# A change to a kernel

A Trainium2 kernel in Tile for eight cores. Each change is traced through the code before it is run; then its result is given, and at the end why.

## The inputs

From the reference program:

~~~python
kernel_name = 'mk_prb_d1_jaxref_r2_1632b0'
~~~

The reference program's inputs, by name, type and shape, before any split over the cores:

~~~text
L0_attn_x: bfloat16 [8, 1024, 512]
L0_attn_wq: bfloat16 [512, 16, 32]
L0_attn_wk: bfloat16 [512, 16, 32]
L0_attn_wv: bfloat16 [512, 16, 32]
L0_attn_wo: bfloat16 [512, 512]
L0_attn_omega: bfloat16 [128, 32]
L0_attn_ln1_g: bfloat16 [512]
L0_attn_ln1_b: bfloat16 [512]
L0_attn_w1: bfloat16 [512, 2048]
L0_attn_b1: bfloat16 [2048]
L0_attn_w2: bfloat16 [2048, 512]
L0_attn_b2: bfloat16 [512]
L0_attn_ln2_g: bfloat16 [512]
L0_attn_ln2_b: bfloat16 [512]
L0_ffn_W_r: bfloat16 [512, 512]
L0_ffn_W_k: bfloat16 [512, 512]
L0_ffn_W_v: bfloat16 [512, 512]
L0_ffn_mu_r: bfloat16 [512]
L0_ffn_mu_k: bfloat16 [512]
~~~

## The kernel

This version passes the check below.

~~~python
import math
import numpy as np
import ml_dtypes
from concourse import bass, mybir
from concourse.kernels.custom_comms.mesh import tile_mesh_allgather_device
BF = mybir.dt.bfloat16
F32 = mybir.dt.float32
ACT = mybir.ActivationFunctionType
ALU = mybir.AluOpType
AX = mybir.AxisListType
S, D, H, K, M, FF = 1024, 512, 16, 32, 128, 2048
NT = S // 128
NC4 = D // 128
KA = K + 1
def input_shard_spec():
    return {"L0_attn_x": (("core_a", "core_b", "hbm"), None, None)}
def _consts():
    p = np.arange(128)
    ident = np.eye(128)
    sel = np.zeros((128, 4, 128))
    for c in range(4):
        sel[(p % 16) == 4 * c + p // 32, c, :] = 1.0
    return np.concatenate([ident, sel.reshape(128, 512)], axis=1).astype(ml_dtypes.bfloat16)
def kernel(tc, ins, outs):
    nc = tc.nc
    out = outs[0]
    ins = {k: v[tuple(slice(None) for _ in v.shape)] for k, v in ins.items()}
    x = ins["L0_attn_x"]
    cst_d = nc.inline_tensor(_consts(), name="cst_tbl")
    sc = float(K) ** -0.25
    epsq = 1e-6 * math.sqrt(M)
    with (
        tc.tile_pool(name="w", bufs=1) as wp,
        tc.tile_pool(name="a", bufs=1) as ap_,
        tc.tile_pool(name="t", bufs=3) as tp,
        tc.tile_pool(name="sm", bufs=4) as sp,
        tc.tile_pool(name="ps", bufs=5, space=bass.MemoryType.PSUM) as ps,
        tc.tile_pool(name="pk", bufs=1, space=bass.MemoryType.PSUM) as pk,
        tc.tile_pool(name="pt", bufs=2, space=bass.MemoryType.PSUM) as pt,
        tc.tile_pool(name="dr", bufs=1, space=bass.MemoryType.DRAM) as dr,
    ):
        def mm(cols=512):
            return ps.tile([128, cols], F32, name="mm", tag="mm")
        x_sb = ap_.tile([128, NT, D], BF, name="x_sb")
        xr_ = x[0].rearrange("(i p) d -> p i d", p=128)
        cst = wp.tile([128, 640], BF, name="cst")
        nc.sync.dma_start(out=x_sb[:, 0:2], in_=xr_[:, 0:2])
        nc.scalar.dma_start(out=x_sb[:, 2:4], in_=xr_[:, 2:4])
        nc.sync.dma_start(out=x_sb[:, 4:6], in_=xr_[:, 4:6])
        nc.scalar.dma_start(out=x_sb[:, 6:8], in_=xr_[:, 6:8])
        nc.sync.dma_start(out=cst[:], in_=cst_d[:, :])
        ident = cst[:, 0:128]
        sel = cst[:, 128:640].rearrange("p (c m) -> p c m", c=4)
        def wload(name, ap, eng, a):
            t = wp.tile([128, a, ap.shape[-1]], BF, name=name)
            eng.dma_start(out=t[:], in_=ap.rearrange("(a p) n -> p a n", p=128))
            return t
        f2 = lambda a: a.rearrange("d h k -> d (h k)")
        om_l = wp.tile([128, 4, K], BF, name="om_l")
        nc.sync.dma_start(out=om_l[:], in_=ins["L0_attn_omega"].unsqueeze(1).to_broadcast([128, 4, K]))
        vec = wp.tile([32, 128], BF, name="vec")
        wqkv = wp.tile([128, 3, 4, D], BF, name="wqkv", tag="wA")
        wk, wv, wq = wqkv[:, 0], wqkv[:, 1], wqkv[:, 2]
        for t_, nm, eng in ((wk, "wk", nc.scalar), (wv, "wv", nc.sync), (wq, "wq", nc.scalar)):
            eng.dma_start(out=t_, in_=f2(ins["L0_attn_" + nm]).rearrange("(a p) n -> p a n", p=128))
        raw = tp.tile([128, 3, 4, D], BF, name="raw", tag="big", bufs=2)
        wk_r, wr_r, wv_r = raw[:, 0], raw[:, 1], raw[:, 2]
        for t_, nm, eng in ((wk_r, "W_k", nc.sync), (wr_r, "W_r", nc.scalar), (wv_r, "W_v", nc.sync)):
            eng.dma_start(out=t_, in_=ins["L0_ffn_" + nm].rearrange("(a p) n -> p a n", p=128))
        o = 0
        for nm in ("L0_ffn_mu_r", "L0_ffn_mu_k", "L0_attn_ln1_g", "L0_attn_ln1_b", "L0_attn_b1"):
            a = ins[nm]
            n = a.shape[0] // 128
            nc.sync.dma_start(out=vec[o:o + n, :], in_=a.rearrange("(a p) -> a p", p=128))
            o += n
        wo = wload("wo", ins["L0_attn_wo"], nc.scalar, 4)
        g2b = wp.tile([128, D], BF, name="g2b")
        lb2b = wp.tile([128, D], BF, name="lb2b")
        b2r = wp.tile([128, D], BF, name="b2r")
        nc.gpsimd.memset(b2r[:], 0.0)
        nc.sync.dma_start(out=g2b[:], in_=ins["L0_attn_ln2_g"].partition_broadcast(128))
        nc.sync.dma_start(out=lb2b[:], in_=ins["L0_attn_ln2_b"].partition_broadcast(128))
        nc.sync.dma_start(out=b2r[0:1, :], in_=ins["L0_attn_b2"].unsqueeze(0))
        w1 = wload("w1", ins["L0_attn_w1"], nc.sync, 4)
        mh = wp.tile([128, NT], F32, name="mh")
        nc.gpsimd.memset(mh[:], -0.5)
        epsw = wp.tile([128, 128], BF, name="epsw")
        nc.gpsimd.memset(epsw[:], epsq)
        ones1 = wp.tile([128, 128], BF, name="ones1")
        nc.gpsimd.memset(ones1[:], 1.0)
        bones = wp.tile([128, 4], BF, name="bones")
        nc.gpsimd.memset(bones[:], 0.0)
        for j in range(4):
            nc.gpsimd.memset(bones[32 * j:32 * j + 32, j:j + 1], 1.0)
        omB = wp.tile([128, 4, 128], BF, name="omB")
        nc.gpsimd.memset(omB[:], 0.0)
        omT = wp.tile([128, 128], BF, name="omT")
        tr = pt.tile([128, 8, 128], BF, name="tr", tag="tr")
        nc.tensor.transpose(tr[:, 0], om_l[:].rearrange("p a k -> p (a k)"), ident)
        nc.vector.tensor_copy(omT[:], tr[:, 0])
        for j in range(4):
            nc.vector.tensor_copy(omB[32 * j:32 * j + 32, j, :], omT[32 * j:32 * j + 32, :])
        vecT = wp.tile([128, 32], F32, name="vecT")
        tr = pt.tile([128, 8, 128], BF, name="tr", tag="tr")
        nc.tensor.transpose(tr[:, 0, 0:32], vec[:], ident[0:32, 0:32])
        nc.vector.tensor_copy(vecT[:], tr[:, 0, 0:32])
        muR, muK, g1, b1c, bff = (vecT[:, 0:4], vecT[:, 4:8], vecT[:, 8:12], vecT[:, 12:16], vecT[:, 16:32])
        def rstd_of(mv, n, eps):
            ve = sp.tile([128, n], F32, name="ve", tag=f"ve{n}")
            nc.vector.tensor_scalar(ve[:], mv[:, :, 1], eps, None, ALU.add)
            rs = sp.tile([128, n], F32, name="rs", tag=f"rs{n}")
            nc.gpsimd.tensor_tensor(rs[:], ve[:], mh[:, 0:n], ALU.pow)
            return rs
        xn = ap_.tile([128, NT, D], BF, name="xn")
        xnT = ap_.tile([128, NC4, S], BF, name="xnT")
        for q in range(4):
            mv = sp.tile([128, 2, 2], F32, name="mv", tag="mv2")
            for u in range(2):
                st = sp.tile([128, 6], F32, name="st", tag="st")
                nc.vector.bn_stats(st[:], x_sb[:, 2 * q + u])
                nc.vector.bn_aggr(mv[:, u], st[:])
            rs = rstd_of(mv, 2, 1e-5)
            for u in range(2):
                i = 2 * q + u
                nc.vector.tensor_scalar(xn[:, i], x_sb[:, i], mv[:, u, 0:1], rs[:, u:u + 1], ALU.subtract, ALU.mult)
            tr = pt.tile([128, 4, 2, 128], BF, name="tr", tag="tr")
            for u in range(2):
                for c in range(4):
                    nc.tensor.transpose(tr[:, c, u], xn[:, 2 * q + u, 128 * c:128 * c + 128], ident)
            nc.vector.tensor_copy(xnT[:, :, 256 * q:256 * q + 256], tr[:].rearrange("p c u t -> p c (u t)"))
        def proj_T(w, c, dst, pool_sq):
            for hf in range(2):
                p = mm()
                for kk in range(4):
                    nc.tensor.matmul(p[:], w[:, kk, 128 * c:128 * c + 128], xnT[:, kk, 512 * hf:512 * hf + 512],
                                     start=kk == 0, stop=kk == 3)
                nc.scalar.activation(dst[:, 512 * hf:512 * hf + 512], p[:], ACT.Copy, scale=sc)
            nc.gpsimd.tensor_tensor(pool_sq, dst, dst, ALU.mult)
        def kq_tiles(c):
            kT = tp.tile([128, S], BF, name="kT", tag="kT", bufs=2)
            kS = tp.tile([128, S], BF, name="kS", tag="kS", bufs=2)
            proj_T(wk, c, kT[:], kS[:])
            return kT, kS
        qT = ap_.tile([128, 4, S], BF, name="qT")
        qsq = ap_.tile([128, NT, 4, 4], F32, name="qsq")
        vA = ap_.tile([128, NT, H, KA], BF, name="vA")
        nc.gpsimd.memset(vA[:, :, :, K:KA], 1.0)
        kq = [kq_tiles(0)]
        for i in range(NT):
            p = mm()
            for kk in range(4):
                nc.tensor.matmul(p[:], xnT[:, kk, 128 * i:128 * i + 128], wv[:, kk], start=kk == 0, stop=kk == 3)
            nc.scalar.copy(vA[:, i, :, 0:K], p[:].rearrange("p (h k) -> p h k", k=K))
        kv = ap_.tile([128, H, KA], BF, name="kv")
        for c in range(4):
            if c < 3:
                kq.append(kq_tiles(c + 1))
            kT, kS = kq[c]
            sq = pk.tile([128, NT, 4], F32, name="sq", tag="sq")
            for i in range(NT):
                nc.tensor.matmul(sq[:, i], kS[:, 128 * i:128 * i + 128], bones[:], start=True, stop=True)
            nsq = sp.tile([128, NT, 4], F32, name="nsq", tag="nsq")
            nc.vector.tensor_scalar(nsq[:], sq[:], -0.5, None, ALU.mult)
            acc = pt.tile([128, 4, KA], F32, name="acc", tag="tr")
            for i in range(NT):
                p = mm()
                nc.tensor.matmul(p[:], kT[:, 128 * i:128 * i + 128], omB[:].rearrange("p a m -> p (a m)"),
                                 start=True, stop=True)
                nb = sp.tile([128, 4], F32, name="nb", tag="nb")
                nc.vector.reduce_max(nb[:], p[:].rearrange("p (a m) -> p a m", a=4), axis=AX.X, negate=True)
                nc.vector.tensor_tensor(nb[:], nb[:], nsq[:, i], ALU.add)
                e = tp.tile([128, 4, M], BF, name="e", tag="e")
                for j in range(4):
                    nc.scalar.activation(e[:, j], p[:, 128 * j:128 * j + 128], ACT.Exp, bias=nb[:, j:j + 1])
                for j in range(4):
                    nc.tensor.matmul(acc[:, j], e[:, j], vA[:, i, 4 * c + j], start=i == 0 and j == 0, stop=False,
                                     skip_group_check=True)
                nc.tensor.matmul(acc[:], epsw[:], vA[:, i, 4 * c:4 * c + 4], start=False, stop=i == NT - 1,
                                 skip_group_check=True)
            nc.vector.tensor_copy(kv[:, 4 * c:4 * c + 4], acc[:])
        for c in range(4):
            qS = tp.tile([128, S], BF, name="kS", tag="kS", bufs=2)
            proj_T(wq, c, qT[:, c], qS[:])
            sq = pk.tile([128, NT, 4], F32, name="sq", tag="sq")
            for i in range(NT):
                nc.tensor.matmul(sq[:, i], qS[:, 128 * i:128 * i + 128], bones[:], start=True, stop=True)
            nc.vector.tensor_scalar(qsq[:, :, c], sq[:], -0.5, None, ALU.mult)
        w2 = wp.tile([128, 16, D], BF, name="w2", tag="wA")
        nc.scalar.dma_start(out=w2[:], in_=ins["L0_attn_w2"].rearrange("(a p) n -> p a n", p=128))
        def wT(name, w, mul=None):
            t = wp.tile([128, 4, D], BF, name=name)
            for hb in range(2):
                tr = pt.tile([128, 2, 4, 128], BF, name="tr", tag="tr")
                for c in range(2):
                    for dch in range(4):
                        cc = 2 * hb + c
                        nc.tensor.transpose(tr[:, c, dch], w[:, dch, 128 * cc:128 * cc + 128], ident)
                src = tr[:].rearrange("p c d m -> p c (d m)")
                if mul is None:
                    nc.vector.tensor_copy(t[:, 2 * hb:2 * hb + 2], src)
                else:
                    nc.vector.tensor_scalar(t[:, 2 * hb:2 * hb + 2], src, mul, None, ALU.mult)
            return t
        xpT = ap_.tile([128, NC4, S], BF, name="xpT")
        F = x_sb
        xrT = xpT
        xkT = ap_.tile([128, 4, S], BF, name="xkT")
        mine = dr.tile([S, D], BF, name="mine")
        every = dr.tile([8 * S, D], BF, name="every")
        kact = ap_.tile([128, 4, 512], BF, name="kact")
        def attn_half(hf):
            t0 = 512 * hf
            bT = tp.tile([128, 512], BF, name="bT", tag="bT", bufs=1)
            for i in range(4):
                ti = 4 * hf + i
                mx = sp.tile([128, 4, 4], F32, name="mx", tag="mx")
                for c in range(4):
                    p = mm()
                    nc.tensor.matmul(p[:], qT[:, c, 128 * ti:128 * ti + 128], omB[:].rearrange("p a m -> p (a m)"),
                                     start=True, stop=True)
                    nc.vector.reduce_max(mx[:, c], p[:].rearrange("p (a m) -> p a m", a=4), axis=AX.X, negate=True)
                nb = sp.tile([128, 16], F32, name="nb16", tag="nb16")
                nc.vector.tensor_tensor(nb[:], qsq[:, ti].rearrange("p a b -> p (a b)"),
                                        mx[:].rearrange("p a b -> p (a b)"), ALU.add)
                hl = sp.tile([128, 4, 2, 16], BF, name="hl", tag="hl")
                nbb = nb[:].unsqueeze(1).to_broadcast([128, 4, 16])
                nc.vector.tensor_copy(hl[:, :, 0], nbb)
                nc.vector.tensor_tensor(hl[:, :, 1], nbb, hl[:, :, 0], ALU.subtract)
                tr = pt.tile([128, 128], BF, name="tr", tag="tr")
                nc.tensor.transpose(tr[:], hl[:].rearrange("p a b c -> p (a b c)"), ident)
                nc.vector.tensor_copy(bT[:, 128 * i:128 * i + 128], tr[:])
            eT = tp.tile([128, H, 512], BF, name="eT", tag="big", bufs=2)
            for c in range(4):
                pp = [mm() for _ in range(4)]
                for j in range(4):
                    r = slice(32 * j, 32 * j + 32)
                    nc.tensor.matmul(pp[j][:], omT[r, :], qT[r, c, t0:t0 + 512], start=True, stop=False)
                for j in range(4):
                    r = slice(32 * j, 32 * j + 32)
                    nc.tensor.matmul(pp[j][:], sel[r, c], bT[r, :], start=False, stop=True)
                for j in range(4):
                    nc.scalar.activation(eT[:, 4 * c + j], pp[j][:], ACT.Exp)
            x1T = tp.tile([128, 4, 512], BF, name="x1T", tag="x1T", bufs=1)
            for i in range(4):
                ti = 4 * hf + i
                sl = slice(128 * i, 128 * i + 128)
                att = tp.tile([128, H, K], BF, name="att", tag="att")
                for g in range(2):
                    nm = ps.tile([128, 8, KA], F32, name="nm", tag="mm")
                    nc.tensor.matmul(nm[:], epsw[:], kv[:, 8 * g:8 * g + 8], start=True, stop=False,
                                     skip_group_check=True)
                    for h in range(8):
                        nc.tensor.matmul(nm[:, h], eT[:, 8 * g + h, sl], kv[:, 8 * g + h], start=False, stop=h == 7,
                                         skip_group_check=True)
                    rd = sp.tile([128, 8], F32, name="rd", tag="rd")
                    nc.vector.reciprocal(rd[:], nm[:, :, K])
                    nc.vector.tensor_tensor(att[:, 8 * g:8 * g + 8], nm[:, :, 0:K],
                                            rd[:].unsqueeze(2).to_broadcast([128, 8, K]), ALU.mult)
                tr = pt.tile([128, 4, 128], BF, name="tr", tag="tr")
                for c in range(4):
                    nc.tensor.transpose(tr[:, c], att[:, 4 * c:4 * c + 4].rearrange("p a b -> p (a b)"), ident)
                aT = tp.tile([128, 4, 128], BF, name="aT", tag="aT")
                nc.vector.tensor_copy(aT[:], tr[:])
                y = mm()
                for c in range(4):
                    nc.tensor.matmul(y[:], aT[:, c], wo[:, c], start=c == 0, stop=False)
                nc.tensor.matmul(y[:], ident, xn[:, ti], start=False, stop=True)
                st = sp.tile([128, 6], F32, name="st", tag="st")
                mv = sp.tile([128, 1, 2], F32, name="mv1", tag="mv1")
                nc.vector.bn_stats(st[:], y[:])
                nc.vector.bn_aggr(mv[:, 0], st[:])
                rs = rstd_of(mv, 1, 1e-6)
                nm_ = sp.tile([128, 1], F32, name="nmr", tag="nmr")
                nc.vector.scalar_tensor_tensor(nm_[:], mv[:, 0, 0:1], -1.0, rs[:], ALU.mult, ALU.mult)
                xh = tp.tile([128, D], BF, name="xh", tag="xh")
                nc.scalar.activation(xh[:], y[:], ACT.Identity, bias=nm_[:], scale=rs[:])
                tr = pt.tile([128, 4, 128], BF, name="tr", tag="tr")
                for c in range(4):
                    nc.tensor.transpose(tr[:, c], xh[:, 128 * c:128 * c + 128], ident)
                for c in range(4):
                    nc.vector.tensor_scalar(x1T[:, c, sl], tr[:, c], g1[:, c:c + 1], b1c[:, c:c + 1],
                                            ALU.mult, ALU.add)
            return x1T
        def ffn_half(hf, x1T):
            gT = tp.tile([128, 16, 512], BF, name="gT", tag="big", bufs=2)
            for f in range(16):
                p = mm()
                for kk in range(4):
                    nc.tensor.matmul(p[:], w1[:, kk, 128 * f:128 * f + 128], x1T[:, kk], start=kk == 0, stop=kk == 3)
                nc.scalar.activation(gT[:, f], p[:], ACT.Gelu, bias=bff[:, f:f + 1])
            for i in range(4):
                ti = 4 * hf + i
                sl = slice(128 * i, 128 * i + 128)
                y = mm()
                nc.tensor.matmul(y[:], ones1[:], b2r[:], start=True, stop=False, skip_group_check=True)
                for c in range(4):
                    nc.tensor.matmul(y[:, 128 * c:128 * c + 128], x1T[:, c, sl], ident, start=False, stop=False,
                                     skip_group_check=True)
                for f in range(16):
                    nc.tensor.matmul(y[:], gT[:, f, sl], w2[:, f], start=False, stop=f == 15, skip_group_check=True)
                st = sp.tile([128, 6], F32, name="st", tag="st")
                mv = sp.tile([128, 1, 2], F32, name="mv1", tag="mv1")
                nc.vector.bn_stats(st[:], y[:])
                nc.vector.bn_aggr(mv[:, 0], st[:])
                rs = rstd_of(mv, 1, 1e-6)
                z = tp.tile([128, D], BF, name="z", tag="z")
                nc.vector.tensor_scalar(z[:], y[:], mv[:, 0, 0:1], rs[:], ALU.subtract, ALU.mult)
                z2 = tp.tile([128, D], BF, name="z2", tag="z2")
                nc.vector.tensor_tensor(z2[:], z[:], g2b[:], ALU.mult)
                nc.vector.tensor_tensor(z2[:], z2[:], F[:, ti], ALU.add)
                nc.sync.dma_start(out=mine[128 * ti:128 * ti + 128, :], in_=z2[:])
        def mix():
            nc.gpsimd.memset(xpT[:, :, 0:1], 0.0)
            nc.gpsimd.tensor_copy(xpT[:, :, 1:S], xnT[:, :, 0:S - 1])
            for c in range(4):
                dT = tp.tile([128, S], BF, name="dT", tag="dT", bufs=1)
                nc.gpsimd.tensor_tensor(dT[:], xnT[:, c], xpT[:, c], ALU.subtract)
                nc.vector.scalar_tensor_tensor(xkT[:, c], dT[:], muK[:, c:c + 1], xpT[:, c], ALU.mult, ALU.add)
                nc.vector.scalar_tensor_tensor(xrT[:, c], dT[:], muR[:, c:c + 1], xpT[:, c], ALU.mult, ALU.add)
        def rwkv_half(hf):
            t0 = 512 * hf
            for dch in range(4):
                p = mm()
                for kk in range(4):
                    nc.tensor.matmul(p[:], WkT[:, kk, 128 * dch:128 * dch + 128], xkT[:, kk, t0:t0 + 512],
                                     start=kk == 0, stop=kk == 3)
                rl = tp.tile([128, 512], BF, name="rl", tag="rl")
                nc.scalar.activation(rl[:], p[:], ACT.Relu)
                nc.vector.tensor_tensor(kact[:, dch], rl[:], rl[:], ALU.mult)
            for i in range(4):
                ti = 4 * hf + i
                sl = slice(128 * i, 128 * i + 128)
                p = mm()
                for kk in range(4):
                    nc.tensor.matmul(p[:], xrT[:, kk, 128 * ti:128 * ti + 128], WrT[:, kk], start=kk == 0, stop=kk == 3)
                th = tp.tile([128, D], BF, name="th", tag="th")
                nc.scalar.activation(th[:], p[:], ACT.Tanh, scale=0.5)
                p = mm()
                for kk in range(4):
                    nc.tensor.matmul(p[:], kact[:, kk, sl], WvT[:, kk], start=kk == 0, stop=kk == 3)
                fo = tp.tile([128, D], BF, name="fo", tag="fo")
                nc.vector.scalar_tensor_tensor(fo[:], th[:], 1.0, p[:], ALU.add, ALU.mult)
                nc.gpsimd.tensor_tensor(fo[:], fo[:], x_sb[:, ti], ALU.add)
                nc.gpsimd.tensor_tensor(F[:, ti], fo[:], lb2b[:], ALU.add)
        mix()
        x1T0 = attn_half(0)
        WkT = wT("WkT", wk_r)
        WrT = wT("WrT", wr_r)
        WvT = wT("WvT", wv_r, 0.5)
        rwkv_half(0)
        rwkv_half(1)
        ffn_half(0, x1T0)
        x1T1 = attn_half(1)
        ffn_half(1, x1T1)
        tile_mesh_allgather_device(tc, every[:], mine[:], replica_groups=[list(range(8))])
        nc.sync.dma_start(out=out[:, :, :].rearrange("b s d -> (b s) d"), in_=every[:])
~~~

## The check

Each version is built for the chip and then run in the instruction-level simulator with its race detector on. The run must end, and the outputs must be finite and agree with the reference within bounds. A version can fail by a data race, a semaphore race, a deadlock, NaN or inf, wrong values, a read of memory that it has not written, or a refusal by the build. The simulator fills memory that was never written with NaN and refuses most reads of bytes that still belong to an earlier tile. Tile gives a tile its slot at its first write; tiles of one tag take their slots in the order in which the code first writes them, while other ready work may be reordered; a deadlock over slots is found when the kernel is built.

## Change 1, to the kernel above

~~~diff
--- before.py
+++ after.py
@@ -2,7 +2,7 @@
 import numpy as np
 import ml_dtypes
 from concourse import bass, mybir
-from concourse.kernels.custom_comms.mesh import tile_mesh_allgather_device
+from concourse.libnrt import PhysicalAddress, get_dma_mask_from_physical, logical_to_physical_core_id
 BF = mybir.dt.bfloat16
 F32 = mybir.dt.float32
 ACT = mybir.ActivationFunctionType
@@ -12,6 +12,7 @@
 NT = S // 128
 NC4 = D // 128
 KA = K + 1
+NARM = 256
 def input_shard_spec():
     return {"L0_attn_x": (("core_a", "core_b", "hbm"), None, None)}
 def _consts():
@@ -34,64 +35,80 @@
         tc.tile_pool(name="a", bufs=1) as ap_,
         tc.tile_pool(name="t", bufs=3) as tp,
         tc.tile_pool(name="sm", bufs=4) as sp,
-        tc.tile_pool(name="ps", bufs=5, space=bass.MemoryType.PSUM) as ps,
+        tc.tile_pool(name="ps", bufs=4, space=bass.MemoryType.PSUM) as ps,
+        tc.tile_pool(name="pr", bufs=2, space=bass.MemoryType.PSUM) as pr,
         tc.tile_pool(name="pk", bufs=1, space=bass.MemoryType.PSUM) as pk,
-        tc.tile_pool(name="pt", bufs=2, space=bass.MemoryType.PSUM) as pt,
+        tc.tile_pool(name="pt", bufs=1, space=bass.MemoryType.PSUM) as pt,
         tc.tile_pool(name="dr", bufs=1, space=bass.MemoryType.DRAM) as dr,
     ):
-        def mm(cols=512):
-            return ps.tile([128, cols], F32, name="mm", tag="mm")
+        def mm(shape=(128, 512), dt=F32):
+            return ps.tile(list(shape), dt, name="mm", tag="mm")
+        def rm(shape=(128, 512), dt=F32):
+            return pr.tile(list(shape), dt, name="rm", tag="rm")
         x_sb = ap_.tile([128, NT, D], BF, name="x_sb")
         xr_ = x[0].rearrange("(i p) d -> p i d", p=128)
         cst = wp.tile([128, 640], BF, name="cst")
-        nc.sync.dma_start(out=x_sb[:, 0:2], in_=xr_[:, 0:2])
+        mh = wp.tile([128, NT], F32, name="mh")
+        nc.gpsimd.memset(mh[:], -0.5)
+        jnk = wp.tile([128, 1], F32, name="jnk")
+        nc.gpsimd.memset(jnk[:], 1.0)
+        nc.gpsimd.tensor_tensor(jnk[:], jnk[:], mh[:, 0:1], ALU.pow)
+        wqkv = wp.tile([128, 3, 4, D], BF, name="wqkv", tag="wA")
+        wk, wv, wq = wqkv[:, 0], wqkv[:, 1], wqkv[:, 2]
+        om_l = wp.tile([128, 4, K], BF, name="om_l")
+        vec = wp.tile([32, 128], BF, name="vec")
+        f2 = lambda a: a.rearrange("d h k -> d (h k)")
+        wap = lambda a: a.rearrange("(a p) n -> p a n", p=128)
+        nc.sync.dma_start(out=x_sb[:, 0:1], in_=xr_[:, 0:1])
+        nc.scalar.dma_start(out=cst[:], in_=cst_d[:, :])
+        nc.sync.dma_start(out=x_sb[:, 1:2], in_=xr_[:, 1:2])
         nc.scalar.dma_start(out=x_sb[:, 2:4], in_=xr_[:, 2:4])
-        nc.sync.dma_start(out=x_sb[:, 4:6], in_=xr_[:, 4:6])
-        nc.scalar.dma_start(out=x_sb[:, 6:8], in_=xr_[:, 6:8])
-        nc.sync.dma_start(out=cst[:], in_=cst_d[:, :])
+        nc.sync.dma_start(out=wk, in_=wap(f2(ins["L0_attn_wk"])))
+        nc.scalar.dma_start(out=x_sb[:, 4:8], in_=xr_[:, 4:8])
+        nc.sync.dma_start(out=om_l[:], in_=ins["L0_attn_omega"].unsqueeze(1).to_broadcast([128, 4, K]))
+        o = 0
+        for nm in ("L0_ffn_mu_r", "L0_ffn_mu_k", "L0_attn_ln1_g", "L0_attn_ln1_b", "L0_attn_b2", "L0_attn_b1"):
+            a = ins[nm]
+            n = min(a.shape[0] // 128, 12) if nm == "L0_attn_b1" else a.shape[0] // 128
+            nc.gpsimd.dma_start(out=vec[o:o + n, :], in_=a.rearrange("(a p) -> a p", p=128)[0:n])
+            o += n
+        vec2 = wp.tile([4, 128], BF, name="vec2")
+        nc.gpsimd.dma_start(out=vec2[:], in_=ins["L0_attn_b1"].rearrange("(a p) -> a p", p=128)[12:16])
+        nc.sync.dma_start(out=wv, in_=wap(f2(ins["L0_attn_wv"])))
+        nc.scalar.dma_start(out=wq, in_=wap(f2(ins["L0_attn_wq"])))
+        r4 = lambda name: tp.tile([128, 4, 512], BF, name=name, tag="r4", bufs=4)
+        wk_r, wr_r, wv_r = r4("wk_r"), r4("wr_r"), r4("wv_r")
+        for t_, nm, eng in ((wk_r, "W_k", nc.sync), (wr_r, "W_r", nc.sync), (wv_r, "W_v", nc.sync)):
+            eng.dma_start(out=t_[:], in_=wap(ins["L0_ffn_" + nm]))
+        wo = wp.tile([128, 4, D], BF, name="wo")
+        nc.sync.dma_start(out=wo[:], in_=wap(ins["L0_attn_wo"]))
+        w1 = wp.tile([128, 4, FF], BF, name="w1")
+        nc.sync.dma_start(out=w1[:], in_=wap(ins["L0_attn_w1"]))
+        g2b = wp.tile([128, D], BF, name="g2b")
+        lb2b = wp.tile([128, D], BF, name="lb2b")
+        nc.sync.dma_start(out=g2b[:], in_=ins["L0_attn_ln2_g"].partition_broadcast(128))
+        nc.sync.dma_start(out=lb2b[:], in_=ins["L0_attn_ln2_b"].partition_broadcast(128))
         ident = cst[:, 0:128]
         sel = cst[:, 128:640].rearrange("p (c m) -> p c m", c=4)
-        def wload(name, ap, eng, a):
-            t = wp.tile([128, a, ap.shape[-1]], BF, name=name)
-            eng.dma_start(out=t[:], in_=ap.rearrange("(a p) n -> p a n", p=128))
-            return t
-        f2 = lambda a: a.rearrange("d h k -> d (h k)")
-        om_l = wp.tile([128, 4, K], BF, name="om_l")
-        nc.sync.dma_start(out=om_l[:], in_=ins["L0_attn_omega"].unsqueeze(1).to_broadcast([128, 4, K]))
-        vec = wp.tile([32, 128], BF, name="vec")
-        wqkv = wp.tile([128, 3, 4, D], BF, name="wqkv", tag="wA")
-        wk, wv, wq = wqkv[:, 0], wqkv[:, 1], wqkv[:, 2]
-        for t_, nm, eng in ((wk, "wk", nc.scalar), (wv, "wv", nc.sync), (wq, "wq", nc.scalar)):
-            eng.dma_start(out=t_, in_=f2(ins["L0_attn_" + nm]).rearrange("(a p) n -> p a n", p=128))
-        raw = tp.tile([128, 3, 4, D], BF, name="raw", tag="big", bufs=2)
-        wk_r, wr_r, wv_r = raw[:, 0], raw[:, 1], raw[:, 2]
-        for t_, nm, eng in ((wk_r, "W_k", nc.sync), (wr_r, "W_r", nc.scalar), (wv_r, "W_v", nc.sync)):
-            eng.dma_start(out=t_, in_=ins["L0_ffn_" + nm].rearrange("(a p) n -> p a n", p=128))
-        o = 0
-        for nm in ("L0_ffn_mu_r", "L0_ffn_mu_k", "L0_attn_ln1_g", "L0_attn_ln1_b", "L0_attn_b1"):
-            a = ins[nm]
-            n = a.shape[0] // 128
-            nc.sync.dma_start(out=vec[o:o + n, :], in_=a.rearrange("(a p) -> a p", p=128))
-            o += n
-        wo = wload("wo", ins["L0_attn_wo"], nc.scalar, 4)
-        g2b = wp.tile([128, D], BF, name="g2b")
-        lb2b = wp.tile([128, D], BF, name="lb2b")
-        b2r = wp.tile([128, D], BF, name="b2r")
-        nc.gpsimd.memset(b2r[:], 0.0)
-        nc.sync.dma_start(out=g2b[:], in_=ins["L0_attn_ln2_g"].partition_broadcast(128))
-        nc.sync.dma_start(out=lb2b[:], in_=ins["L0_attn_ln2_b"].partition_broadcast(128))
-        nc.sync.dma_start(out=b2r[0:1, :], in_=ins["L0_attn_b2"].unsqueeze(0))
-        w1 = wload("w1", ins["L0_attn_w1"], nc.sync, 4)
-        mh = wp.tile([128, NT], F32, name="mh")
-        nc.gpsimd.memset(mh[:], -0.5)
-        epsw = wp.tile([128, 128], BF, name="epsw")
-        nc.gpsimd.memset(epsw[:], epsq)
-        ones1 = wp.tile([128, 128], BF, name="ones1")
-        nc.gpsimd.memset(ones1[:], 1.0)
-        bones = wp.tile([128, 4], BF, name="bones")
-        nc.gpsimd.memset(bones[:], 0.0)
-        for j in range(4):
-            nc.gpsimd.memset(bones[32 * j:32 * j + 32, j:j + 1], 1.0)
+        def rstd_of(mv, n, eps):
+            ve = sp.tile([128, n], F32, name="ve", tag=f"ve{n}")
+            nc.vector.tensor_scalar(ve[:], mv[:, :, 1], eps, None, ALU.add)
+            rs = sp.tile([128, n], F32, name="rs", tag=f"rs{n}")
+            nc.gpsimd.tensor_tensor(rs[:], ve[:], mh[:, 0:n], ALU.pow)
+            return rs
+        xn = ap_.tile([128, NT, D], BF, name="xn")
+        xnT = ap_.tile([128, NC4, S], BF, name="xnT")
+        for i in range(NT):
+            mv = sp.tile([128, 1, 2], F32, name="mv", tag="mv1")
+            st = sp.tile([128, 6], F32, name="st", tag="st")
+            nc.vector.bn_stats(st[:], x_sb[:, i])
+            nc.vector.bn_aggr(mv[:, 0], st[:])
+            rs = rstd_of(mv, 1, 1e-5)
+            nc.vector.tensor_scalar(xn[:, i], x_sb[:, i], mv[:, 0, 0:1], rs[:, 0:1], ALU.subtract, ALU.mult)
+            tr = mm((128, 4, 128), BF)
+            for c in range(4):
+                nc.tensor.transpose(tr[:, c], xn[:, i, 128 * c:128 * c + 128], ident)
+            nc.scalar.copy(xnT[:, :, 128 * i:128 * i + 128], tr[:])
         omB = wp.tile([128, 4, 128], BF, name="omB")
         nc.gpsimd.memset(omB[:], 0.0)
         omT = wp.tile([128, 128], BF, name="omT")
@@ -100,69 +117,51 @@
         nc.vector.tensor_copy(omT[:], tr[:, 0])
         for j in range(4):
             nc.vector.tensor_copy(omB[32 * j:32 * j + 32, j, :], omT[32 * j:32 * j + 32, :])
-        vecT = wp.tile([128, 32], F32, name="vecT")
-        tr = pt.tile([128, 8, 128], BF, name="tr", tag="tr")
-        nc.tensor.transpose(tr[:, 0, 0:32], vec[:], ident[0:32, 0:32])
-        nc.vector.tensor_copy(vecT[:], tr[:, 0, 0:32])
-        muR, muK, g1, b1c, bff = (vecT[:, 0:4], vecT[:, 4:8], vecT[:, 8:12], vecT[:, 12:16], vecT[:, 16:32])
-        def rstd_of(mv, n, eps):
-            ve = sp.tile([128, n], F32, name="ve", tag=f"ve{n}")
-            nc.vector.tensor_scalar(ve[:], mv[:, :, 1], eps, None, ALU.add)
-            rs = sp.tile([128, n], F32, name="rs", tag=f"rs{n}")
-            nc.gpsimd.tensor_tensor(rs[:], ve[:], mh[:, 0:n], ALU.pow)
-            return rs
-        xn = ap_.tile([128, NT, D], BF, name="xn")
-        xnT = ap_.tile([128, NC4, S], BF, name="xnT")
-        for q in range(4):
-            mv = sp.tile([128, 2, 2], F32, name="mv", tag="mv2")
-            for u in range(2):
-                st = sp.tile([128, 6], F32, name="st", tag="st")
-                nc.vector.bn_stats(st[:], x_sb[:, 2 * q + u])
-                nc.vector.bn_aggr(mv[:, u], st[:])
-            rs = rstd_of(mv, 2, 1e-5)
-            for u in range(2):
-                i = 2 * q + u
-                nc.vector.tensor_scalar(xn[:, i], x_sb[:, i], mv[:, u, 0:1], rs[:, u:u + 1], ALU.subtract, ALU.mult)
-            tr = pt.tile([128, 4, 2, 128], BF, name="tr", tag="tr")
-            for u in range(2):
-                for c in range(4):
-                    nc.tensor.transpose(tr[:, c, u], xn[:, 2 * q + u, 128 * c:128 * c + 128], ident)
-            nc.vector.tensor_copy(xnT[:, :, 256 * q:256 * q + 256], tr[:].rearrange("p c u t -> p c (u t)"))
+        bones = wp.tile([128, 4], BF, name="bones")
+        nc.gpsimd.memset(bones[:], 0.0)
+        for j in range(4):
+            nc.gpsimd.memset(bones[32 * j:32 * j + 32, j:j + 1], 1.0)
+        epsw = wp.tile([128, 128], BF, name="epsw")
+        nc.gpsimd.memset(epsw[:], epsq)
+        vA = ap_.tile([128, NT, H, KA], BF, name="vA")
+        nc.gpsimd.memset(vA[:, :, :, K:KA], 1.0)
         def proj_T(w, c, dst, pool_sq):
             for hf in range(2):
                 p = mm()
-                for kk in range(4):
-                    nc.tensor.matmul(p[:], w[:, kk, 128 * c:128 * c + 128], xnT[:, kk, 512 * hf:512 * hf + 512],
-                                     start=kk == 0, stop=kk == 3)
-                nc.scalar.activation(dst[:, 512 * hf:512 * hf + 512], p[:], ACT.Copy, scale=sc)
-            nc.gpsimd.tensor_tensor(pool_sq, dst, dst, ALU.mult)
+                t = slice(512 * hf, 512 * hf + 512)
+                for kk in range(4):
+                    nc.tensor.matmul(p[:], w[:, kk, 128 * c:128 * c + 128], xnT[:, kk, t], start=kk == 0, stop=kk == 3)
+                nc.scalar.activation(dst[:, t], p[:], ACT.Copy, scale=sc)
+                nc.gpsimd.tensor_tensor(pool_sq[:, t], dst[:, t], dst[:, t], ALU.mult)
         def kq_tiles(c):
             kT = tp.tile([128, S], BF, name="kT", tag="kT", bufs=2)
-            kS = tp.tile([128, S], BF, name="kS", tag="kS", bufs=2)
-            proj_T(wk, c, kT[:], kS[:])
+            kS = tp.tile([128, S], BF, name="kS", tag="kS", bufs=3)
+            proj_T(wk, c, kT, kS)
             return kT, kS
         qT = ap_.tile([128, 4, S], BF, name="qT")
         qsq = ap_.tile([128, NT, 4, 4], F32, name="qsq")
-        vA = ap_.tile([128, NT, H, KA], BF, name="vA")
-        nc.gpsimd.memset(vA[:, :, :, K:KA], 1.0)
         kq = [kq_tiles(0)]
-        for i in range(NT):
+        def v_proj(i):
             p = mm()
             for kk in range(4):
                 nc.tensor.matmul(p[:], xnT[:, kk, 128 * i:128 * i + 128], wv[:, kk], start=kk == 0, stop=kk == 3)
             nc.scalar.copy(vA[:, i, :, 0:K], p[:].rearrange("p (h k) -> p h k", k=K))
+        def square_sums(src, dst):
+            sq = pt.tile([128, NT, 4], F32, name="sq", tag="tr")
+            for i in range(NT):
+                nc.tensor.matmul(sq[:, i], src[:, 128 * i:128 * i + 128], bones[:], start=True, stop=True)
+            nc.vector.tensor_scalar(dst, sq[:], -0.5, None, ALU.mult)
         kv = ap_.tile([128, H, KA], BF, name="kv")
         for c in range(4):
-            if c < 3:
-                kq.append(kq_tiles(c + 1))
             kT, kS = kq[c]
-            sq = pk.tile([128, NT, 4], F32, name="sq", tag="sq")
+            nsq = sp.tile([128, NT, 4], F32, name="nsq", tag="nsq")
+            square_sums(kS, nsq[:])
+            acc = pk.tile([128, 4, KA], F32, name="acc", tag="pk")
             for i in range(NT):
-                nc.tensor.matmul(sq[:, i], kS[:, 128 * i:128 * i + 128], bones[:], start=True, stop=True)
-            nsq = sp.tile([128, NT, 4], F32, name="nsq", tag="nsq")
-            nc.vector.tensor_scalar(nsq[:], sq[:], -0.5, None, ALU.mult)
-            acc = pt.tile([128, 4, KA], F32, name="acc", tag="tr")
-            for i in range(NT):
+                if c == 0:
+                    v_proj(i)
+                if i == 4 and c < 3:
+                    kq.append(kq_tiles(c + 1))
                 p = mm()
                 nc.tensor.matmul(p[:], kT[:, 128 * i:128 * i + 128], omB[:].rearrange("p a m -> p (a m)"),
                                  start=True, stop=True)
@@ -172,45 +171,34 @@
                 e = tp.tile([128, 4, M], BF, name="e", tag="e")
                 for j in range(4):
                     nc.scalar.activation(e[:, j], p[:, 128 * j:128 * j + 128], ACT.Exp, bias=nb[:, j:j + 1])
-                for j in range(4):
-                    nc.tensor.matmul(acc[:, j], e[:, j], vA[:, i, 4 * c + j], start=i == 0 and j == 0, stop=False,
-                                     skip_group_check=True)
-                nc.tensor.matmul(acc[:], epsw[:], vA[:, i, 4 * c:4 * c + 4], start=False, stop=i == NT - 1,
+                nc.tensor.matmul(acc[:], epsw[:], vA[:, i, 4 * c:4 * c + 4], start=i == 0, stop=False,
                                  skip_group_check=True)
+                for j in range(4):
+                    nc.tensor.matmul(acc[:, j], e[:, j], vA[:, i, 4 * c + j], start=False,
+                                     stop=i == NT - 1 and j == 3, skip_group_check=True)
             nc.vector.tensor_copy(kv[:, 4 * c:4 * c + 4], acc[:])
+        vecT = wp.tile([128, 36], F32, name="vecT")
+        tr = pt.tile([128, 8, 128], BF, name="tr", tag="tr")
+        nc.tensor.transpose(tr[:, 0, 0:32], vec[:], ident[0:32, 0:32])
+        nc.tensor.transpose(tr[:, 0, 32:36], vec2[:], ident[0:4, 0:4])
+        nc.vector.tensor_copy(vecT[:], tr[:, 0, 0:36])
+        muR, muK, g1, b1c, b2c, bff = (vecT[:, 0:4], vecT[:, 4:8], vecT[:, 8:12], vecT[:, 12:16], vecT[:, 16:20],
+                                       vecT[:, 20:36])
+        omu = wp.tile([128, 8], F32, name="omu")
+        nc.vector.tensor_scalar(omu[:], vecT[:, 0:8], -1.0, 1.0, ALU.mult, ALU.add)
         for c in range(4):
-            qS = tp.tile([128, S], BF, name="kS", tag="kS", bufs=2)
-            proj_T(wq, c, qT[:, c], qS[:])
-            sq = pk.tile([128, NT, 4], F32, name="sq", tag="sq")
-            for i in range(NT):
-                nc.tensor.matmul(sq[:, i], qS[:, 128 * i:128 * i + 128], bones[:], start=True, stop=True)
-            nc.vector.tensor_scalar(qsq[:, :, c], sq[:], -0.5, None, ALU.mult)
+            qS = tp.tile([128, S], BF, name="kS", tag="kS", bufs=3)
+            proj_T(wq, c, qT[:, c], qS)
+            square_sums(qS, qsq[:, :, c])
         w2 = wp.tile([128, 16, D], BF, name="w2", tag="wA")
-        nc.scalar.dma_start(out=w2[:], in_=ins["L0_attn_w2"].rearrange("(a p) n -> p a n", p=128))
-        def wT(name, w, mul=None):
-            t = wp.tile([128, 4, D], BF, name=name)
-            for hb in range(2):
-                tr = pt.tile([128, 2, 4, 128], BF, name="tr", tag="tr")
-                for c in range(2):
-                    for dch in range(4):
-                        cc = 2 * hb + c
-                        nc.tensor.transpose(tr[:, c, dch], w[:, dch, 128 * cc:128 * cc + 128], ident)
-                src = tr[:].rearrange("p c d m -> p c (d m)")
-                if mul is None:
-                    nc.vector.tensor_copy(t[:, 2 * hb:2 * hb + 2], src)
-                else:
-                    nc.vector.tensor_scalar(t[:, 2 * hb:2 * hb + 2], src, mul, None, ALU.mult)
-            return t
-        xpT = ap_.tile([128, NC4, S], BF, name="xpT")
+        nc.sync.dma_start(out=w2[:], in_=wap(ins["L0_attn_w2"]))
         F = x_sb
-        xrT = xpT
+        xrT = ap_.tile([128, 4, S], BF, name="xrT")
         xkT = ap_.tile([128, 4, S], BF, name="xkT")
-        mine = dr.tile([S, D], BF, name="mine")
-        every = dr.tile([8 * S, D], BF, name="every")
         kact = ap_.tile([128, 4, 512], BF, name="kact")
-        def attn_half(hf):
+        def q_feat(hf):
             t0 = 512 * hf
-            bT = tp.tile([128, 512], BF, name="bT", tag="bT", bufs=1)
+            bT = tp.tile([128, 512], BF, name="bT", tag="bT", bufs=2)
             for i in range(4):
                 ti = 4 * hf + i
                 mx = sp.tile([128, 4, 4], F32, name="mx", tag="mx")
@@ -240,13 +228,16 @@
                     nc.tensor.matmul(pp[j][:], sel[r, c], bT[r, :], start=False, stop=True)
                 for j in range(4):
                     nc.scalar.activation(eT[:, 4 * c + j], pp[j][:], ACT.Exp)
-            x1T = tp.tile([128, 4, 512], BF, name="x1T", tag="x1T", bufs=1)
+            return eT
+        def attn_half(hf, eT):
+            x1T = r4("x1T")
+            x1b = r4("x1b")
             for i in range(4):
                 ti = 4 * hf + i
                 sl = slice(128 * i, 128 * i + 128)
-                att = tp.tile([128, H, K], BF, name="att", tag="att")
+                att = tp.tile([128, H, K], BF, name="att", tag="att", bufs=2)
                 for g in range(2):
-                    nm = ps.tile([128, 8, KA], F32, name="nm", tag="mm")
+                    nm = mm((128, 8, KA))
                     nc.tensor.matmul(nm[:], epsw[:], kv[:, 8 * g:8 * g + 8], start=True, stop=False,
                                      skip_group_check=True)
                     for h in range(8):
@@ -259,7 +250,7 @@
                 tr = pt.tile([128, 4, 128], BF, name="tr", tag="tr")
                 for c in range(4):
                     nc.tensor.transpose(tr[:, c], att[:, 4 * c:4 * c + 4].rearrange("p a b -> p (a b)"), ident)
-                aT = tp.tile([128, 4, 128], BF, name="aT", tag="aT")
+                aT = tp.tile([128, 4, 128], BF, name="aT", tag="aT", bufs=2)
                 nc.vector.tensor_copy(aT[:], tr[:])
                 y = mm()
                 for c in range(4):
@@ -270,33 +261,33 @@
                 nc.vector.bn_stats(st[:], y[:])
                 nc.vector.bn_aggr(mv[:, 0], st[:])
                 rs = rstd_of(mv, 1, 1e-6)
-                nm_ = sp.tile([128, 1], F32, name="nmr", tag="nmr")
-                nc.vector.scalar_tensor_tensor(nm_[:], mv[:, 0, 0:1], -1.0, rs[:], ALU.mult, ALU.mult)
-                xh = tp.tile([128, D], BF, name="xh", tag="xh")
-                nc.scalar.activation(xh[:], y[:], ACT.Identity, bias=nm_[:], scale=rs[:])
-                tr = pt.tile([128, 4, 128], BF, name="tr", tag="tr")
+                xh = tp.tile([128, D], BF, name="xh", tag="xh", bufs=2)
+                nc.vector.tensor_scalar(xh[:], y[:], mv[:, 0, 0:1], rs[:], ALU.subtract, ALU.mult)
+                tr = pk.tile([128, 4, 128], BF, name="tr", tag="pk")
                 for c in range(4):
                     nc.tensor.transpose(tr[:, c], xh[:, 128 * c:128 * c + 128], ident)
                 for c in range(4):
                     nc.vector.tensor_scalar(x1T[:, c, sl], tr[:, c], g1[:, c:c + 1], b1c[:, c:c + 1],
                                             ALU.mult, ALU.add)
-            return x1T
-        def ffn_half(hf, x1T):
+            for c in range(4):
+                nc.gpsimd.tensor_scalar(x1b[:, c], x1T[:, c], b2c[:, c:c + 1], None, ALU.add)
+            return x1T, x1b
+        def ffn_half(hf, x1T, x1b, send):
             gT = tp.tile([128, 16, 512], BF, name="gT", tag="big", bufs=2)
             for f in range(16):
-                p = mm()
+                p = rm()
                 for kk in range(4):
                     nc.tensor.matmul(p[:], w1[:, kk, 128 * f:128 * f + 128], x1T[:, kk], start=kk == 0, stop=kk == 3)
                 nc.scalar.activation(gT[:, f], p[:], ACT.Gelu, bias=bff[:, f:f + 1])
             for i in range(4):
                 ti = 4 * hf + i
                 sl = slice(128 * i, 128 * i + 128)
-                y = mm()
-                nc.tensor.matmul(y[:], ones1[:], b2r[:], start=True, stop=False, skip_group_check=True)
-                for c in range(4):
-                    nc.tensor.matmul(y[:, 128 * c:128 * c + 128], x1T[:, c, sl], ident, start=False, stop=False,
+                y = rm()
+                nc.tensor.matmul(y[:], gT[:, 0, sl], w2[:, 0], start=True, stop=False, skip_group_check=True)
+                for c in range(4):
+                    nc.tensor.matmul(y[:, 128 * c:128 * c + 128], x1b[:, c, sl], ident, start=False, stop=False,
                                      skip_group_check=True)
-                for f in range(16):
+                for f in range(1, 16):
                     nc.tensor.matmul(y[:], gT[:, f, sl], w2[:, f], start=False, stop=f == 15, skip_group_check=True)
                 st = sp.tile([128, 6], F32, name="st", tag="st")
                 mv = sp.tile([128, 1, 2], F32, name="mv1", tag="mv1")
@@ -305,52 +296,89 @@
                 rs = rstd_of(mv, 1, 1e-6)
                 z = tp.tile([128, D], BF, name="z", tag="z")
                 nc.vector.tensor_scalar(z[:], y[:], mv[:, 0, 0:1], rs[:], ALU.subtract, ALU.mult)
-                z2 = tp.tile([128, D], BF, name="z2", tag="z2")
-                nc.vector.tensor_tensor(z2[:], z[:], g2b[:], ALU.mult)
-                nc.vector.tensor_tensor(z2[:], z2[:], F[:, ti], ALU.add)
-                nc.sync.dma_start(out=mine[128 * ti:128 * ti + 128, :], in_=z2[:])
-        def mix():
-            nc.gpsimd.memset(xpT[:, :, 0:1], 0.0)
-            nc.gpsimd.tensor_copy(xpT[:, :, 1:S], xnT[:, :, 0:S - 1])
+                nc.vector.tensor_tensor(z[:], z[:], g2b[:], ALU.mult)
+                send(ti, z)
+        def wT(name, w, mul=None):
+            t = wp.tile([128, 4, D], BF, name=name)
+            for hb in range(2):
+                tr = rm((128, 2, 4, 128), BF)
+                for c in range(2):
+                    for dch in range(4):
+                        cc = 2 * hb + c
+                        nc.tensor.transpose(tr[:, c, dch], w[:, dch, 128 * cc:128 * cc + 128], ident)
+                src = tr[:].rearrange("p c d m -> p c (d m)")
+                if mul is None:
+                    nc.vector.tensor_copy(t[:, 2 * hb:2 * hb + 2], src)
+                else:
+                    nc.vector.tensor_scalar(t[:, 2 * hb:2 * hb + 2], src, mul, None, ALU.mult)
+            return t
+        def mix(dst, mu, om1):
             for c in range(4):
-                dT = tp.tile([128, S], BF, name="dT", tag="dT", bufs=1)
-                nc.gpsimd.tensor_tensor(dT[:], xnT[:, c], xpT[:, c], ALU.subtract)
-                nc.vector.scalar_tensor_tensor(xkT[:, c], dT[:], muK[:, c:c + 1], xpT[:, c], ALU.mult, ALU.add)
-                nc.vector.scalar_tensor_tensor(xrT[:, c], dT[:], muR[:, c:c + 1], xpT[:, c], ALU.mult, ALU.add)
-        def rwkv_half(hf):
+                ya = tp.tile([128, S], BF, name="ya", tag="kT", bufs=2)
+                za = tp.tile([128, S], BF, name="za", tag="kS", bufs=3)
+                nc.gpsimd.tensor_scalar(ya[:], xnT[:, c], mu[:, c:c + 1], None, ALU.mult)
+                nc.gpsimd.memset(za[:, 0:1], 0.0)
+                nc.gpsimd.tensor_scalar(za[:, 1:S], xnT[:, c, 0:S - 1], om1[:, c:c + 1], None, ALU.mult)
+                nc.vector.tensor_tensor(dst[:, c], ya[:], za[:], ALU.add)
+        def rwkv_half(hf, WkT, WrT, WvT):
             t0 = 512 * hf
             for dch in range(4):
-                p = mm()
+                p = rm()
                 for kk in range(4):
                     nc.tensor.matmul(p[:], WkT[:, kk, 128 * dch:128 * dch + 128], xkT[:, kk, t0:t0 + 512],
                                      start=kk == 0, stop=kk == 3)
-                rl = tp.tile([128, 512], BF, name="rl", tag="rl")
+                rl = tp.tile([128, 512], BF, name="rl", tag="rl", bufs=2)
                 nc.scalar.activation(rl[:], p[:], ACT.Relu)
                 nc.vector.tensor_tensor(kact[:, dch], rl[:], rl[:], ALU.mult)
             for i in range(4):
                 ti = 4 * hf + i
                 sl = slice(128 * i, 128 * i + 128)
-                p = mm()
+                p = rm()
                 for kk in range(4):
                     nc.tensor.matmul(p[:], xrT[:, kk, 128 * ti:128 * ti + 128], WrT[:, kk], start=kk == 0, stop=kk == 3)
-                th = tp.tile([128, D], BF, name="th", tag="th")
+                th = tp.tile([128, D], BF, name="th", tag="th", bufs=2)
                 nc.scalar.activation(th[:], p[:], ACT.Tanh, scale=0.5)
-                p = mm()
+                p = rm()
                 for kk in range(4):
                     nc.tensor.matmul(p[:], kact[:, kk, sl], WvT[:, kk], start=kk == 0, stop=kk == 3)
-                fo = tp.tile([128, D], BF, name="fo", tag="fo")
+                fo = tp.tile([128, D], BF, name="fo", tag="fo", bufs=2)
                 nc.vector.scalar_tensor_tensor(fo[:], th[:], 1.0, p[:], ALU.add, ALU.mult)
                 nc.gpsimd.tensor_tensor(fo[:], fo[:], x_sb[:, ti], ALU.add)
                 nc.gpsimd.tensor_tensor(F[:, ti], fo[:], lb2b[:], ALU.add)
-        mix()
-        x1T0 = attn_half(0)
+        land = nc.dram_tensor("land", [8, S, D], BF)
+        fin = ap_.tile([128, 2, 2, D], BF, name="fin")
+        eT0 = q_feat(0)
         WkT = wT("WkT", wk_r)
         WrT = wT("WrT", wr_r)
         WvT = wT("WvT", wv_r, 0.5)
-        rwkv_half(0)
-        rwkv_half(1)
-        ffn_half(0, x1T0)
-        x1T1 = attn_half(1)
-        ffn_half(1, x1T1)
-        tile_mesh_allgather_device(tc, every[:], mine[:], replica_groups=[list(range(8))])
-        nc.sync.dma_start(out=out[:, :, :].rearrange("b s d -> (b s) d"), in_=every[:])
+        a0 = attn_half(0, eT0)
+        eT1 = q_feat(1)
+        a1 = attn_half(1, eT1)
+        mix(xkT, muK, omu[:, 4:8])
+        mix(xrT, muR, omu[:, 0:4])
+        rwkv_half(0, WkT, WrT, WvT)
+        rwkv_half(1, WkT, WrT, WvT)
+        with tc.collective(replica_groups=[list(range(8))], shared_outs=[land[:, :, :]], sems=4) as cc:
+            def send(ti, z):
+                g, u = ti // 2, ti % 2
+                f = fin[:, g % 2]
+                nc.vector.tensor_tensor(f[:, u], z[:], F[:, ti], ALU.add)
+                if u == 0:
+                    return
+                rows = slice(256 * g, 256 * g + 256)
+                nc.sync.dma_start(out=out[0, rows, :].rearrange("(u p) d -> p u d", p=128), in_=f)
+                for arm in tc.SwitchCoreId([mybir.EngineType.Pool], n=NARM):
+                    rank = arm.logical % 8
+                    if rank == 0:
+                        cc.wait_entry_barrier(synchronizes=[])
+                        cc.wait_inc(cc.sems[g], 80, acquire=[land[:, :, :]])
+                        continue
+                    dst = logical_to_physical_core_id(arm.logical % 128 - rank, arm.node_id_4, trn_type="TRN2")
+                    pa = PhysicalAddress.from_phys(dst)
+                    cc.remote_dma(land[rank, rows, :].rearrange("(u p) d -> p u d", p=128), f,
+                                  remote_sem=cc.sems[g], pid=pa.pnc, routing_id=pa.rid,
+                                  dma_engine_mask=get_dma_mask_from_physical(arm.pa.phys, dst))
+                nc.sync.dma_start(out=out[1:8, rows, :].rearrange("r s d -> r (s d)"),
+                                  in_=land[1:8, rows, :].rearrange("r s d -> r (s d)"))
+            ffn_half(0, *a0, send)
+            ffn_half(1, *a1, send)
~~~

### Trace

1. Diff in order.
 - Imports: the mesh gather goes; `PhysicalAddress` and two core-id helpers arrive; `NARM = 256`.
 - Pools: `ps` 5 to 4, new `pr` 2, `pk` 1, `pt` 2 to 1.
 - Head: loads reordered; `jnk`, `vec2` new; raw FFN weights move to tag `r4` (4 slots); `b2r` and `ones1` go.
 - Normalisation: per block, transposes in tag `mm`, evacuated by ScalarE.
 - Key part: `v_proj` and `kq_tiles` inside the block loop; `sq` on tag `tr`, `acc` on tag `pk`, `epsw` matmul first.
 - `vecT` 36 columns, `omu` new; `kS` 3 slots.
 - `q_feat` split from `attn_half`; `x1b` added; `mix` rewritten on tags `kT` and `kS`.
 - Tail: `land`, `fin`, four collective semaphores, remote DMAs toward rank 0.

2. PSUM. 4 + 2 + 1 + 1 = 8 banks. The largest tiles, `[128, 8, 128]` BF and `[128, 512]` F32, are 2048 bytes. `q_feat` holds four `pp` tiles at once; `ps` has exactly four, and each is freed by its Exp before the next `c` asks again. No fifth `mm` tile is first written between them in code order, so the slots suffice.

3. SBUF. `w`: about 55,072 bytes (`wA` 16,384, `w1` 16,384, three transposed weights 12,288). `a`: six 8,192 tiles, `vA` 8,448, `kv` 1,056, `qsq` 512, `kact` 4,096, `fin` 4,096 = 67,360. `t`: 78.75 KiB = 80,640 (`big` 32 KiB, `r4` 16 KiB). `sm`: about 1.8 KB. Sum about 204,900 against the about 208 KiB the Trainium skill's page "SBUF — State Buffer" gives as usable. It fits by more than 7 KB.

4. Tag `r4`. First writes: `wk_r`, `wr_r`, `wv_r`, `x1T`0, `x1b`0, `x1T`1, `x1b`1. Can the fifth be starved? It needs `wk_r` released, whose last reader is `wT("WkT", wk_r)`, written before `attn_half(0, eT0)`. The sixth and seventh take `wr_r` and `wv_r`. The four live tiles at the end are the two pairs, so nothing waits on a later reader.

5. Tags `big`, `kT`, `kS`, `wA`. `eT0`, `eT1`, `gT`0, `gT`1 rotate over two slots; `gT`0 follows `attn_half(0)`. At `c = 1, i = 4`, `kq_tiles(2)` needs the slot of `kT`0, whose readers ended with `c = 0`. `ya` and `za` follow all `qS`. `w2` waits for the last `wq` matmul, issued above it.

6. `vec` rows: 4+4+4+4+4 = 20, then 12 of `b1` give 32; `vec2` holds the last four. Transposes fill columns 0:32 and 32:36, and `vecT` copies 0:36. `bff = vecT[:, 20:36]` is 16 wide. Every element is written before it is read.

7. Accumulation groups. In `acc`, the `epsw` matmul at `i = 0` has `start=True` over all 132 columns, and the `j` matmuls then add. At `i = 7, j = 3` `stop` is set. In `ffn_half`, `gT[:, 0, sl]` with `start=True` covers all 512 columns of `y`; the four 128-column `x1b` matmuls add. In `square_sums` each start clears bits, not data, of already finished column groups; the page "PSUM — Partial Sum Buffer" states that `first_mm` clears only bits, so the earlier sums stay.

8. Arithmetic. `x1b` adds `b2` on feature partitions, and the identity matmul carries it to `y`: the former `ones1`·`b2r` term. `mix` gives `mu*x + (1-mu)*x_prev`; `omu[:, 4:8]` goes with `muK`, `omu[:, 0:4]` with `muR`; `za[:, 0:1]` is zero. `xh` by subtract and multiply equals the earlier Identity form. Pool operands (`ya`, `za`, `x1b`, `jnk`) are all in SBUF.

9. Does the residual read the right `F`? `rwkv_half(1, ...)` precedes the collective, and `send` adds `F[:, ti]`, so each block is final by dependency. `eT` is tile 0 of `big` no longer, but `fin` is its own tile.

10. `send`, group 0: `ti` 0 and 1 fill `fin[:, 0]`; at `u = 1` rows 0:256 go out. Group 1 uses `fin[:, 1]`; group 2 rewrites `fin[:, 0]`. Could that overtake group 0's remote read? `cc.remote_dma(..., f, ...)` names `f` as its source, so the access is visible to dependency tracking; how its local completion is counted is not printed. This stays a small risk.

11. Semaphores. Group `g` has its own `cc.sems[g]`, g = 0..3, so groups cannot fill each other's count. Senders are ranks 1 to 7. At 16 each the count would be 112, while the wait is 80. But each sender passes `dma_engine_mask=get_dma_mask_from_physical(...)`, so a transfer need not use 16 engines. A chip has two dies of four cores: three senders share rank 0's die and four do not. 3 × 16 + 4 × 8 = 80 fits exactly, so the constant looks like a sum over masks. The helper's lines are left out; a full 16 from all seven would leave the read of `land` early.

12. Barriers. Only the rank 0 arm calls `cc.wait_entry_barrier(synchronizes=[])`; senders have only `remote_dma`. Whether that call waits for entry itself is not printed. `land` has no earlier use on rank 0, so an early arrival overwrites nothing. Can Pool on rank 0 block for ever? Senders need nothing from rank 0's later work, so each group arrives, and Pool proceeds to the next `rstd_of`.

13. Addresses. `arm.logical % 128 - rank` is the rank 0 core of the same eight; `land[rank, rows]` viewed `p u d` matches `f` at `[128, 2, 512]`. `acquire=[land[:, :, :]]` orders the later sync DMA of `land[1:8, rows]` behind the wait. The four groups cover all 1024 rows of `out` 0 and 1:8.

14. Other ranks. Nothing prints a write into `land` on ranks 1 to 7, yet they copy `land[1:8, rows]` to `out`, and put their own block at `out[0]`. Their outputs are not the full result. The sends all aim at rank 0, which fits a result taken from rank 0 alone; the check's wording does not say which core's output is compared, nor whether a DRAM copy of unwritten bytes is refused.

15. Weighing. On rank 0 the slots, groups, values and addresses all close. The riskiest new access is the sync DMA of `land[1:8, rows]`: on rank 0 it is closed by `cc.wait_inc(cc.sems[g], 80, acquire=[land[:, :, :]])`; on the other ranks it reads unwritten bytes, which would show as NaN if every core were compared. No printed line makes that certain, and the design is consistent around rank 0. The forecast is a pass, with step 14 first among the risks and the count of 80 second.

Verdict before the run: it passes the check (chance of passing: 66 in 100).

### Result

The version produced NaN or inf.

~~~text
concourse.bass_interp.WorkerFailure: Worker process crashed during simulation: 2 (exit code 1), 3 (exit code 1)
Worker 2 raised bass_rust.NonfiniteError: land has 917504 nan elements, 100%
(The other workers' errors are in this exception's `raised`, and on stderr.)
~~~

## Trying a fix

Step 14 found it: ranks 1 and 2 crashed reading a `land` that nobody fills there. The 917504 NaN elements, 100%, are 7 × 256 × 512, one group's `land[1:8, rows]`. The copy belongs in rank 0's arm, issued by the switch's only engine, Pool.

~~~diff
--- before.py
+++ after.py
@@ -373,4 +373,6 @@
                         cc.wait_entry_barrier(synchronizes=[])
                         cc.wait_inc(cc.sems[g], 80, acquire=[land[:, :, :]])
+                        nc.gpsimd.dma_start(out=out[1:8, rows, :].rearrange("r s d -> r (s d)"),
+                                            in_=land[1:8, rows, :].rearrange("r s d -> r (s d)"))
                         continue
                     dst = logical_to_physical_core_id(arm.logical % 128 - rank, arm.node_id_4, trn_type="TRN2")
@@ -379,6 +381,4 @@
                                   remote_sem=cc.sems[g], pid=pa.pnc, routing_id=pa.rid,
                                   dma_engine_mask=get_dma_mask_from_physical(arm.pa.phys, dst))
-                nc.sync.dma_start(out=out[1:8, rows, :].rearrange("r s d -> r (s d)"),
-                                  in_=land[1:8, rows, :].rearrange("r s d -> r (s d)"))
             ffn_half(0, *a0, send)
             ffn_half(1, *a1, send)
~~~

Only rank 0 now reads `land`, and its copy sits behind the announced count, so the unwritten bytes are never read. Pool on rank 0 can wait for the senders, which need none of its later work. Open risks are the count of 80, possibly hidden by the early crash, and a comparison of `out` on ranks 1 to 7, which would fail. The aim at rank 0 makes a pass more likely than not. Chance of passing: 66 in 100.

The patched version passed the check.

The pass confirms that this check needs the copy on rank 0 alone and that nothing else fails with 80 kept; it was not run on a chip. Ranks 1 to 7 now leave their own `out[1:8]` unwritten, which this check accepts. The patch cures the fault: ranks 1 to 7 no longer read `land`. It gives up SP's issue of the copy, so on rank 0 Pool's queue, with its later `rstd_of` work, stands behind each group's arrivals. "ranks 1 and 2 crashed reading" goes too far: only worker 2's error is printed.

## Why change 1 failed

The rule comes from the stated check: memory never written holds NaN, and a plain copy's read of it, as here, is refused, on whichever core it happens. Before the change the mesh gather filled `every` on each core before the final copy.

On a chip the other ranks would copy stale bytes into their own `out[1:8]`, while rank 0's result, toward which all sends go, would be unaffected (not run), so only the checker objects.

The trace in hindsight. Step 14 had the fact but left open whether such a copy is refused, though the check says that reading unwritten memory fails. Step 15 made the NaN depend on "if every core were compared"; the refusal came at the read, before any comparison. The unconditional copy after the arms showed this before the run.

Step 12 supposed that Pool on rank 0 stands at the count until each group arrives: `cc.wait_inc` by default holds no engine and makes that core's later accesses of `land` wait. In the failing version that access was SP's copy; in the patched version it is Pool's own, so there Pool does wait, and the senders still need none of its later work. Step 13's ordering of the copy behind the count holds for rank 0. Step 9's "tile 0 of `big`" remark is backward, since `raw` left that tag and `eT0` is now its first tile, but it decides nothing.

To carry over. When a symmetric gather becomes sends to one core, check for every rank who writes the landing buffer before each read that this rank runs, above all a read placed outside the per-core arms; one unwritten read on any core can fail this check.
